# A change to a kernel

A Trainium2 kernel in raw Bass. Each change is traced through the code before it is run; then its result is given, and at the end why.

## The inputs

The reference program's inputs, by name, type and shape:

~~~text
L0_attn_h: float32 [4, 1024, 128]
L0_attn_ln_w: float32 [2, 128]
L0_attn_ln_b: float32 [2, 128]
L0_attn_Wk: float32 [2, 128, 128]
L0_attn_Wv: float32 [2, 128, 128]
L0_attn_Wr: float32 [2, 128, 128]
L0_attn_Wo: float32 [2, 128, 128]
L0_ffn_router_w: float32 [128, 8]
L0_ffn_router_b: float32 [8]
L0_ffn_w_c_fc: float32 [8, 128, 512]
L0_ffn_b_c_fc: float32 [8, 1, 512]
L0_ffn_w_gate: float32 [8, 128, 512]
L0_ffn_b_gate: float32 [8, 1, 512]
L0_ffn_w_c_proj: float32 [8, 512, 128]
L0_ffn_b_c_proj: float32 [8, 1, 128]
~~~

## The kernel

This version passes the check below. Parts that the changes do not touch are left out, as marked.

~~~python
from contextlib import ExitStack
import numpy as np
import concourse.bass as bass
from concourse import mybir
ALU = mybir.AluOpType
ACT = mybir.ActivationFunctionType
AX = mybir.AxisListType
F32 = mybir.dt.float32
F32R = mybir.dt.float32r
BF16 = mybir.dt.bfloat16
U32 = mybir.dt.uint32
P = 128
B, T, L = 4, 1024, 2
TILES = T // P
HT = TILES // 2
HALF = HT * P
QUARTERS = 4
QT = TILES // QUARTERS
E, K, H = 8, 2, 512
HC = H // P
CAP = int(1.2 * K * T // E)
COLS = CAP + CAP % 2
PART = 104
PARTS = 3
SLOTS = PART * PARTS
GROUPS = -(-E * SLOTS // (4 * P))
ROWS = GROUPS * 4 * P
POINTS = E * HC
FAR = float(1 << 20)
EPS = 1e-5
DECAY = 0.95
assert CAP <= COLS <= SLOTS and L == 2 and K == 2
RING = 4
OUT_RING = 3
SLOT_RING = 3
TENSOR_HEAD = [("turn", 0, 0), ("kvr", 0, 0), ("turn", 0, 1), ("kvr", 0, 1), ("out", 0, 0), ("out", 0, 1),
# ... lines 37 to 40 left out
SCALAR_HEAD = [("turned", 0, 0), ("high", 0, 0), ("kr", 0, 0), ("turned", 0, 1), ("high", 1, 0), ("kr", 0, 1),
# ... lines 42 to 45 left out
VECTOR_HEAD = [("stats", 0, 0), ("stats", 0, 1), ("norm", 0, 0), ("norm", 0, 1), ("mix", 0, 0), ("mix", 0, 1),
# ... lines 47 to 53 left out
POOL_HEAD = [("rstd", 0, 0), ("rstd", 0, 1), ("low", 0, 0), ("low", 1, 0), ("rstd", 0, 2), ("rstd", 0, 3),
# ... lines 55 to 59 left out
FILL = {("weights", 0, 0): 12, ("turn", 0, 0): 5, ("kvr", 0, 0): 5, ("kvr", 0, 1): 1, ("turn", 0, 2): 11,
        ("kvr", 0, 2): 4, ("kvr", 0, 3): 1, ("turn", 0, 4): 3, ("turn", 0, 5): 6, ("turn", 1, 2): 9, ("kvr", 1, 2): 2,
        ("kvr", 1, 3): 2, ("slots", 0, 0): 10}
TENSOR_MIX = {9: [("turn", 0)], 10: [("kvr", 0)], 12: [("turn", 1)], 13: [("kvr", 1)], 14: [("out", 0)],
              17: [("out", 1)], 18: [("turn", 2)], 20: [("kvr", 2)], 21: [("turn", 3)], 22: [("kvr", 3)],
              24: [("out", 2)], 26: [("out", 3)]}
TENSOR_ROUTE = {2: [("turn", 4)], 3: [("turn", 5)], 4: [("logits", 0)], 5: [("logits", 1)], 8: [("count", 0)]}
SCALAR_MIX = {9: [("turned", 0)], 10: [("kr", 0)], 12: [("turned", 1)], 13: [("kr", 1)], 19: [("turned", 2)],
              20: [("kr", 2)], 21: [("turned", 3)], 23: [("kr", 3)]}
SCALAR_ROUTE = {2: [("turned", 4)], 4: [("turned", 5)], 6: [("lead", 0)]}
VECTOR_MIX = {6: [("norm", 0)], 9: [("norm", 1)], 11: [("mix", 0)], 14: [("mix", 1)], 15: [("add", 0), ("stats", 2)],
# ... lines 71 to 73 left out
VECTOR_AHEAD = {27: [("stats", 0)], 31: [("stats", 1)]}
VECTOR_ROUTE = {0: [("norm", 4)], 1: [("norm", 5)], 4: [("top", 0)], 5: [("top", 1), ("choice", 0)], 8: [("rows", 0)]}
VECTOR_COMBINE = {10: [("gather_sum", 1, 0)], 13: [("final_norm", 1, 0)], 29: [("gather_sum", 1, 1)],
                  31: [("final_norm", 1, 1)], 3: [("gather_sum", 2, 2)], 6: [("final_norm", 2, 2)],
                  7: [("gather_sum", 2, 3)], 9: [("final_norm", 2, 3)]}
VECTOR_COMBINE_LAST = {3: [("gather_sum", 2, 2)], 6: [("final_norm", 2, 2)], 7: [("gather_sum", 2, 3)],
# ... lines 80 to 82 left out
POOL_MIX = {15: [("rstd", 2)], 17: [("rstd", 3)], 26: [("rstd", 4)], 31: [("rstd", 5)]}
POOL_AHEAD = {28: [("rstd", 0)], 31: [("rstd", 1)]}
POOL_ROUTE = {6: [("shares", 0)]}
SCATTER_FROM = 9
GATHERS = {**{p: (2, 12 + p) for p in range(0, 4)}, **{p: (1, p - 4) for p in range(4, 9)},
           **{p: (1, p - 20) for p in range(25, 32)}}
GATHERS_LAST = {**{p: (2, 12 + p) for p in range(0, 4)}, **{p: (1, p - 4) for p in range(4, 20)}}
POOL_COMBINE = {10: [(1, 0)], 29: [(1, 1)], 3: [(2, 2)], 7: [(2, 3)]}
POOL_COMBINE_LAST = {3: [(2, 2)], 7: [(2, 3)], 10: [(1, 0)], 14: [(1, 1)], 18: [(1, 2)], 22: [(1, 3)]}
OUT_STORES = {0: [(2, 1), (2, 2)], 1: [(2, 3)], 2: [(1, 0)]}
OUT_STORES_LAST = {0: [(2, 1), (2, 2)], 1: [(2, 3)], 2: [(1, 0)], 3: [(1, 1)], 4: [(1, 2)], 5: [(1, 3)]}
PROJECTIONS = ({1: (0,), 2: (1,), 3: (2,)}, {2: (0,), 3: (1, 2)})
SLOT_TURNS = {6: (0, 3), 18: (0, 4), 28: (1, 0), 29: (1, 1), 30: (1, 2)}
VECTOR_TAIL = [("gather_sum", 0), ("gather_sum", 1), ("gather_sum", 2), ("final_norm", 0), ("gather_sum", 3),
               ("final_norm", 1), ("final_norm", 2), ("final_norm", 3)]
def nth(b, per, k):
    return b * per + k
def step(b, n):
    return nth(b, 4, n + 1) if n < 4 else nth(b, 2, n - 3)
def mixed_by(b):
    return 4 * (max(b, 1) + 1)
def banks_between(b):
    return 2 if b < 2 else 1
def stored(b, i):
    return len([c for c in range(E * (b + 1)) if c % OUT_RING == i])
def later(b):
    return b > 0
def time_mix_moe(nc, h, ln_w, ln_b, Wk, Wv, Wr, Wo, router_w, router_b, w_fc, b_fc, w_gate, b_gate,
                 w_proj, b_proj, out):
    with ExitStack() as ctx:
        def sb(name, shape, dt=F32):
            return ctx.enter_context(nc.sbuf_tensor(name, shape, dt))
        def sem(name):
            return ctx.enter_context(nc.semaphore(name))
        ident = sb("ident", [P, P])
        upto = sb("upto", [P, P], BF16)
        ones = sb("ones", [P, P], BF16)
        decay = sb("decay", [P, HALF])
        power = sb("power", [P, HT])
        expert_id = sb("expert_id", [P, TILES * K * E])
        expert_base = sb("expert_base", [P, TILES * K * E])
        lnw_sb = sb("lnw_sb", [P, L])
        lnb_sb = sb("lnb_sb", [P, L])
        w_mix = sb("w_mix", [P, 4 * L, P])
        router_sb = sb("router_sb", [P, E])
        rbias_sb = sb("rbias_sb", [P, E])
        fc_hi = sb("fc_hi", [P, E, H], F32R)
        fc_lo = sb("fc_lo", [P, E, H], F32R)
        gate_hi = sb("gate_hi", [P, E, H], F32R)
        gate_lo = sb("gate_lo", [P, E, H], F32R)
        proj_sb = sb("proj_sb", [P, E, HC, P])
        bfc_sb = sb("bfc_sb", [P, E, HC])
        bgate_sb = sb("bgate_sb", [P, E, HC])
        bproj_sb = sb("bproj_sb", [P, E, P])
# ... lines 137 to 141 left out
        shifted = sb("shifted", [P, 2, 3, TILES])
        rstd = sb("rstd", [P, 2, 3, TILES])
# ... lines 144 to 146 left out
        x_ln = sb("x_ln", [P, RING, TILES, P])
# ... lines 148 to 153 left out
        share = sb("share", [P, RING, TILES, K])
# ... lines 155 to 166 left out
        hidden = sb("hidden", [P, 2, HC, SLOTS])
        o_sb = sb("o_sb", [PART, OUT_RING, PARTS, P])
        picked = sb("picked", [P, TILES, K, P])
        w_raw = picked[:, 0:L * 2, :, :].rearrange("p (w l) k d -> p (w l k) d", l=L)
        w_in = prod[:, :, :, :].rearrange("p r c s -> p r (c s)")[:, :, 0:2 * H]
        y_stats = sb("y_stats", [P, TILES, 6])
        y_moments = sb("y_moments", [P, TILES, 2])
        y_shifted = sb("y_shifted", [P, TILES])
        y_rstd = sb("y_rstd", [P, TILES])
        pair = [[ctx.enter_context(nc.psum_tensor(f"pair{i}{n}", [P, 512], F32)) for n in "gh"] for i in range(2)]
        ps_o = ctx.enter_context(nc.psum_tensor("ps_o", [P, 512], F32))
        bank = [ctx.enter_context(nc.psum_tensor(f"bank{i}", [P, 512], F32)) for i in range(3)]
        def mix_banks(b, n):
            if banks_between(b) == 2 and n % 2:
                return pair[0][0], pair[0][1], pair[1][0]
            return bank
        def out_bank(b, n):
            if b >= 2:
                return bank[1 + n % 2]
            return pair[1][1] if b == 0 and n % 2 else ps_o
        def route_banks(b):
            return (pair[1][1],) * 3 if b == 0 else bank
        def route_turned(b):
            return picked[:, HT:TILES, :, :].rearrange("p j k d -> p (j k d)") if b == 0 else normT
        slot_rows = nc.dram_tensor("slot_rows", [ROWS, P], F32, kind="Internal").ap()
        expert_rows = [nc.dram_tensor(f"expert_rows{i}", [E * SLOTS, P], F32, kind="Internal").ap()
# ... lines 193 to 243 left out
        slots_copied = sem("slots_copied")
        weights_high = sem("weights_high")
        weights_split = sem("weights_split")
        g_made = sem("g_made")
        h_made = sem("h_made")
        g_copied = sem("g_copied")
        prod_made = sem("prod_made")
        hidden_made = sem("hidden_made")
        o_made = sem("o_made")
        o_copied = sem("o_copied")
        o_stored = [sem(f"o_stored{i}") for i in range(OUT_RING)]
        gathered = [sem(f"gathered{q}") for q in range(QUARTERS)]
        part_made = sem("part_made")
        y_made = sem("y_made")
        y_stats_made = sem("y_stats_made")
        y_moments_made = sem("y_moments_made")
        y_shifted_made = sem("y_shifted_made")
        y_rstd_made = sem("y_rstd_made")
        y_normed = sem("y_normed")
        out_stored = [sem(f"out_stored{q}") for q in range(QUARTERS)]
        h_view = h.rearrange("b (j p) d -> b p j d", p=P)
        out_view = out.rearrange("b (j p) d -> b p j d", p=P)
        slot_view = slot_rows.rearrange("(g j p) d -> g p j d", p=P, j=4)
        expert_view = [rows.rearrange("(e i p) d -> e p i d", i=PARTS, p=PART) for rows in expert_rows]
        block = ctx.enter_context(nc.Block())
        @block.sync
        def _(sp):
            def load_x(b):
                if b >= 2:
                    sp.wait_ge(normed_made[1], nth(b - 2, 2, 2))
                sp.dma_start(x_in[:, b % 2, :, :], h_view[b]).then_inc(x_loaded[b % 2], 16)
            def load_expert(e):
                if e >= 2:
                    sp.wait_ge(weights_split, e - 1)
                sp.dma_start(w_in[:, e % 2, 0:H], w_gate[e]).then_inc(expert_weights_in[e % 2], 16)
                sp.dma_start(w_in[:, e % 2, H:2 * H], w_fc[e]).then_inc(expert_weights_in[e % 2], 16)
            def load_slots(b, groups):
                for g in groups:
                    if g == 0:
                        sp.wait_ge(scattered, nth(b, 16 * TILES * K, 16 * TILES * K))
                        if later(b):
                            sp.wait_ge(slots_turned, nth(b - 1, GROUPS, GROUPS))
                        else:
                            sp.wait_ge(rows_zeroed, 16 * GROUPS)
                    elif g >= SLOT_RING:
                        sp.wait_ge(slots_turned, nth(b, GROUPS, g - SLOT_RING + 1))
                    sp.dma_start(slot_x[:, g % SLOT_RING, :, :], slot_view[g]).then_inc(slots_loaded[g], 16)
            def store_expert(b, e):
                if e == 0 and b >= 2:
                    for q in range(QUARTERS):
                        sp.wait_ge(gathered[q], nth(b - 2, 16 * K * QT, 16 * K * QT))
                sp.wait_ge(o_copied, nth(b, E, e + 1))
                i = (b * E + e) % OUT_RING
                sp.dma_start(expert_view[b % 2][e], o_sb[:, i, :, :]).then_inc(o_stored[i], 16)
            def store_out(b, q):
                sp.wait_ge(y_normed, nth(b, QUARTERS, q + 1))
                sp.dma_start(out_view[b][:, QT * q:QT * q + QT, :],
                             picked[:, QT * q:QT * q + QT, 0, :]).then_inc(out_stored[q], 16)
            def period(b):
                for e in range(E):
                    if e == 5 and b + 1 < B:
                        load_slots(b + 1, range(SLOT_RING))
                    store_expert(b, e)
                    if e == 1 and b + 3 < B:
                        load_x(b + 3)
                    for behind, q in (OUT_STORES if b + 1 < B else OUT_STORES_LAST).get(e, ()):
                        if b >= behind:
                            store_out(b - behind, q)
                    if e == 5 and b + 1 < B:
                        load_slots(b + 1, range(SLOT_RING, GROUPS))
            load_x(0)
            for i, w in ((2, Wr), (3, Wo)):
                sp.dma_start(w_raw[:, L * i:L * i + L, :], w.rearrange("l e d -> e l d")).then_inc(mix_weights_in, 16)
            load_expert(0)
            load_expert(1)
            load_x(1)
            sp.dma_start(router_sb[:, :], router_w).then_inc(router_in, 16)
            sp.dma_start(rbias_sb[:, :], router_b.partition_broadcast(P)).then_inc(router_in, 16)
            sp.wait_ge(zeroed, 1)
            for g in range(GROUPS):
                sp.dma_start(slot_view[g], slot_x[:, 0, :, :]).then_inc(rows_zeroed, 16)
            load_expert(2)
            load_expert(3)
            with nc.allow_non_contiguous_dma("per-feature columns"):
                sp.dma_start(bfc_sb[:, :, :], b_fc.rearrange("e a (c p) -> p e (a c)", p=P)).then_inc(small_in, 16)
                sp.dma_start(bgate_sb[:, :, :], b_gate.rearrange("e a (c p) -> p e (a c)", p=P)).then_inc(small_in, 16)
            for e in range(4, E):
                load_expert(e)
            sp.dma_start(bproj_sb[:, :, :], b_proj.rearrange("e a d -> (e a d)").partition_broadcast(P))\
              .then_inc(bproj_in, 16)
            for e in range(E):
                sp.dma_start(proj_sb[:, e, :, :], w_proj[e].rearrange("(c p) d -> p c d", p=P)).then_inc(proj_in, 16)
            load_x(2)
            load_slots(0, range(GROUPS))
            for b in range(B):
                period(b)
            for q in range(QUARTERS):
                store_out(B - 1, q)
            for q in range(QUARTERS):
                sp.wait_ge(out_stored[q], nth(B, 16, 0))
        @block.tensor
        def _(pe):
            def fill(stage, b, n, ps):
                for _ in range(FILL.get((stage, b, n), 0)):
                    nc.tensor.matmul(ps[:, :].rearrange("p (j d) -> p j d", d=P), ones[:, :],
                                     ones[:, :].rearrange("p (o d) -> p o d", o=1).to_broadcast([P, 4, P]),
                                     start=True, stop=True)
            def turn(b, n):
                last = n // 4
                between = banks_between(b)
                if not last and step(b, n) > between:
# ... lines 355 to 371 left out
                for j in range(HT):
                    mm = nc.tensor.transpose(ps[:, P * j:P * j + P], source[:, HT * (n % 2) + j, :], ident[:, :])
                mm.then_inc(turned_ps[last], 1)
            def kvr(b, n):
                half = slice(HALF * (n % 2), HALF * (n % 2) + HALF)
# ... lines 377 to 403 left out
            def out(b, n):
# ... lines 405 to 414 left out
                for j in range(HT):
                    mm = nc.tensor.matmul(out_bank(b, n)[:, P * j:P * j + P],
                                          mixed[:, HALF * (n % 2) + P * j:HALF * (n % 2) + P * j + P],
                                          w_mix[:, 3 * L + n // 2, :], start=True, stop=True)
                mm.then_inc(out_made, 1)
            def logits(b, half):
                pe.wait_ge(router_in, 16 * 2)
# ... lines 422 to 429 left out
                for j in range(HT):
                    t = HT * half + j
                    mm = nc.tensor.matmul(route_banks(b)[2][:, E * t:E * t + E], route_turned(b)[:, P * t:P * t + P],
                                          router_sb[:, :], start=True, stop=True)
                mm.then_inc(logits_made, 1)
            def count(b, _):
                if later(b):
# ... lines 437 to 451 left out
                for j in range(TILES):
                    mm = nc.tensor.matmul(counts[:, :, 1, :], ones[:, :],
                                          chosen[:, j:j + 1, 0, :].to_broadcast([P, TILES, E]),
                                          start=False, stop=(j == TILES - 1), skip_group_check=True)
                mm.then_inc(counts_made, 1)
            stages = {"turn": turn, "kvr": kvr, "out": out, "logits": logits, "count": count}
            def turn_slots(b, g):
                mixed = min(step(b + 1, 3), 4 * B)
                if g == 0:
                    pe.wait_ge(r_copied, mixed)
                    pe.wait_ge(turned_sb[1], step(b, 5))
                if g == 1:
                    pe.wait_ge(k_copied, mixed)
                    pe.wait_ge(x_added, mixed - 1)
                    pe.wait_ge(rows_made, b + 1)
                if g == 2:
                    pe.wait_ge(kv_made, mixed)
                    pe.wait_ge(x_added, mixed)
                    pe.wait_ge(logits_copied, nth(b, 2, 2))
                if g < 2 and later(b):
                    pe.wait_ge(slots_copied, nth(b - 1, GROUPS, 4 + g))
                if g >= 3:
                    pe.wait_ge(slots_copied, nth(b, GROUPS, g - 2))
                if g == 3 and b + 1 < B:
                    pe.wait_ge(turned_sb[1], step(b + 1, 5))
                if g == 4 and b + 1 < B:
                    pe.wait_ge(rows_made, b + 2)
                if g == 4 and b + 2 < B:
                    pe.wait_ge(x_added, step(b + 2, 0))
                fill("slots", b, g, bank[g % 3])
                pe.wait_ge(slots_loaded[g], nth(b, 16, 16))
                for j in range(4):
                    mm = nc.tensor.transpose(bank[g % 3][:, P * j:P * j + P], slot_x[:, g % SLOT_RING, j, :],
                                             ident[:, :])
                mm.then_inc(slots_turned, 1)
            def hidden_pair(b, e, j):
                c = e * HC + j
                cols = slice(e * SLOTS, e * SLOTS + COLS)
                chunk = slice(P * j, P * j + P)
                if j == 0:
                    pe.wait_ge(slots_copied, nth(b, GROUPS, (e * SLOTS + COLS - 1) // (4 * P) + 1))
                    if not later(b):
                        pe.wait_ge(weights_split, e + 1)
# ... lines 495 to 500 left out
                for which, (hi, lo, made) in enumerate(((gate_hi, gate_lo, g_made), (fc_hi, fc_lo, h_made))):
                    ps = pair[c % 2][which][:, 0:COLS]
                    nc.tensor.matmul(ps, hi[:, e, chunk], slotT_hi[:, cols], start=True, stop=False)
                    nc.tensor.matmul(ps, hi[:, e, chunk], slotT_lo[:, cols], start=False, stop=False)
                    nc.tensor.matmul(ps, lo[:, e, chunk], slotT_hi[:, cols], start=False, stop=True).then_inc(made, 1)
            def project(b, e, part):
                if part == 0:
                    pe.wait_ge(hidden_made, nth(b, 2 * E, 2 * e + 2))
                    if e or later(b):
                        pe.wait_ge(o_copied, nth(b, E, e))
                if not later(b) and e == 0 and part == 0:
                    pe.wait_ge(proj_in, 16 * E)
                    pe.wait_ge(x_added, step(1, 3))
                for c in range(HC):
                    mm = nc.tensor.matmul(ps_o[0:PART, P * part:P * part + P],
                                          hidden[:, e % 2, c, PART * part:PART * part + PART], proj_sb[:, e, c, :],
                                          start=(c == 0), stop=(c == HC - 1))
                if part == PARTS - 1:
                    mm.then_inc(o_made, 1)
            def period(b):
                for point in range(POINTS):
                    e, j = divmod(point, HC)
                    hidden_pair(b, e, j)
                    if b + 1 < B:
                        for name, n in TENSOR_ROUTE.get(point, ()):
                            stages[name](b + 1, n)
                    if e > 0:
                        for part in PROJECTIONS[b + 2 < B].get(j, ()):
                            project(b, e - 1, part)
                    if point == 1 and b > 0:
                        for part in range(PARTS):
                            project(b - 1, E - 1, part)
                    if point in SLOT_TURNS:
                        ahead, g = SLOT_TURNS[point]
                        if b + ahead < B:
                            turn_slots(b + ahead, g)
                    if b + 2 < B:
                        for name, n in TENSOR_MIX.get(point, ()):
                            stages[name](b + 2, n)
            pe.wait_ge(consts_made, 6)
            fill("weights", 0, 0, ps_o)
            pe.wait_ge(mix_weights_in, 16 * 4)
            for i in range(4 * L):
                mm = nc.tensor.transpose(pair[0][i // 4][:, P * (i % 4):P * (i % 4) + P], w_raw[:, i, :], ident[:, :])
            mm.then_inc(weights_turned, 1)
            for name, b, n in TENSOR_HEAD:
                stages[name](b, n)
            for g in range(3):
                turn_slots(0, g)
            for b in range(B):
                period(b)
            for part in range(PARTS):
                project(B - 1, E - 1, part)
        @block.scalar
        def _(act):
            def turned(b, n):
                half = n % 2
                last = n // 4
                act.wait_ge(turned_ps[last], step(b, n))
                if last and later(b):
                    act.wait_ge(r_made, mixed_by(b) - 1 + half)
                elif not last and step(b, n) > 2:
                    act.wait_ge(r_made, step(b, n) - 2)
                if n < 2 and b >= 2:
                    act.wait_ge(logits_made, nth(b - 1, 2, half + 1))
                if last and not later(b):
                    act.wait_ge(weights_turned, 1)
                tokens = slice(HALF * half, HALF * half + HALF)
                if not last:
                    nc.scalar.activation(normT[:, tokens], mix_banks(b, n)[0][:, :], ACT.Identity,
                                         bias=lnb_sb[:, n // 2:n // 2 + 1],
                                         scale=lnw_sb[:, n // 2:n // 2 + 1]).then_inc(turned_sb[0], 1)
                else:
                    nc.scalar.activation(route_turned(b)[:, tokens], route_banks(b)[0][:, :], ACT.Copy)\
                      .then_inc(turned_sb[1], 1)
# ... lines 576 to 590 left out
            def lead(b, _):
                act.wait_ge(gap_made, nth(b, 1, 1))
                if later(b):
                    act.wait_ge(share_made, nth(b - 1, 1, 1))
                nc.scalar.activation(gap_t[:, :], gap[:, :], ACT.Tanh, scale=0.5).then_inc(gap_turned, 1)
            stages = {"turned": turned, "kr": kr, "lead": lead}
            def copy_slots(b, g):
                act.wait_ge(slots_turned, nth(b, GROUPS, g + 1))
                if later(b):
                    act.wait_ge(h_made, nth(b - 1, POINTS, HC * min(E, (4 * P * (g + 1) - 1) // SLOTS + 1)))
                nc.scalar.activation(slotT_hi[:, 4 * P * g:4 * P * g + 4 * P], bank[g % 3][:, :], ACT.Copy)\
                  .then_inc(slots_high, 1)
            def high(e, _):
                act.wait_ge(expert_weights_in[e % 2], 32 * (e // 2 + 1))
                nc.scalar.activation(gate_hi[:, e, :], w_in[:, e % 2, 0:H], ACT.Copy)
                nc.scalar.activation(fc_hi[:, e, :], w_in[:, e % 2, H:2 * H], ACT.Copy).then_inc(weights_high, 1)
            def gate_copy(b, e, j):
                c = e * HC + j
                act.wait_ge(g_made, nth(b, POINTS, c + 1))
                if c == 0 and not later(b):
                    act.wait_ge(small_in, 16 * 2)
                if c >= 2 or later(b):
                    act.wait_ge(prod_made, nth(b, POINTS, c - 1))
                nc.scalar.activation(gate_s[:, c % 2, :], pair[c % 2][0][:, 0:COLS], ACT.Identity,
                                     bias=bgate_sb[:, e, j:j + 1]).then_inc(g_copied, 1)
            def silu(b, e, i):
                act.wait_ge(prod_made, nth(b, POINTS, e * HC + 2 * i + 2))
                if e >= 2 or later(b):
                    act.wait_ge(o_made, nth(b, E, e - 1))
                nc.scalar.activation(hidden[:, e % 2, 2 * i:2 * i + 2, 0:COLS], prod[:, e % 2, 2 * i:2 * i + 2, :],
                                     ACT.Silu).then_inc(hidden_made, 1)
            stages["high"] = high
            def period(b):
                for point in range(POINTS):
                    e, j = divmod(point, HC)
                    gate_copy(b, e, j)
                    if j == 0 and e > 0:
                        silu(b, e - 1, 1)
                    if point == 0 and b > 0:
                        silu(b - 1, E - 1, 1)
                    if j == 2:
                        silu(b, e, 0)
                    if b + 1 < B:
                        for name, n in SCALAR_ROUTE.get(point, ()):
                            stages[name](b + 1, n)
                    if point in SLOT_TURNS:
                        ahead, g = SLOT_TURNS[point]
                        if b + ahead < B:
                            copy_slots(b + ahead, g)
                    if b + 2 < B:
                        for name, n in SCALAR_MIX.get(point, ()):
                            stages[name](b + 2, n)
# ... lines 643 to 663 left out
        def _(dve):
            def source_of(b, n):
                return (x_in, x_mid, x_in)[n // 2][:, b % 2, :, :]
# ... lines 667 to 682 left out
            def norm_of(b, n):
# ... lines 684 to 688 left out
                if last and b >= RING:
                    dve.wait_ge(y_made, nth(b - RING, QUARTERS, QUARTERS))
                dve.wait_ge(moments_made[last], step(b, n))
                dst = x_ln[:, b % RING, :, :] if last else normed
# ... lines 693 to 696 left out
            def skip_sum(b, _):
                dve.wait_ge(x_added, step(b, 1))
                dve.wait_ge(normed_made[0], step(b, 1))
                nc.vector.tensor_tensor(x_in[:, b % 2, :, :], x_in[:, b % 2, :, :], x_mid[:, b % 2, :, :], ALU.add)\
                  .then_inc(skip_made, 1)
            def mix(b, n):
# ... lines 703 to 716 left out
                nc.vector.scalar_tensor_tensor(mixed[:, lo:hi], mixed[:, lo:hi], 1.0, kv_sb[:, lo:hi],
                                               ALU.add, ALU.mult).then_inc(mixed_made, 1)
            def add(b, n):
                layer, half = divmod(n, 2)
                tiles = slice(HT * half, HT * half + HT)
# ... lines 722 to 733 left out
            def slots_low(b, g):
                cols = slice(4 * P * g, 4 * P * g + 4 * P)
                dve.wait_ge(slots_high, nth(b, GROUPS, g + 1))
                nc.vector.tensor_tensor(slotT_lo[:, cols], bank[g % 3][:, :], slotT_hi[:, cols].bitcast(F32),
                                        ALU.subtract).then_inc(slots_copied, 1)
            def top(b, half):
                tiles = range(HT * half, HT * half + HT)
                dve.wait_ge(router_in, 16 * 2)
                dve.wait_ge(logits_made, nth(b, 2, half + 1 if later(b) else 2))
                if later(b):
                    dve.wait_ge(top_index_made, nth(b - 1, 2, half + 1))
                nc.vector.tensor_tensor(logit[:, HT * half:HT * half + HT, :],
                                        route_banks(b)[2][:, HT * E * half:HT * E * half + HT * E]
                                        .rearrange("p (j e) -> p j e", e=E),
                                        rbias_sb[:, :].rearrange("p (o e) -> p o e", o=1).to_broadcast([P, HT, E]),
                                        ALU.add).then_inc(logits_copied, 1)
                dve.wait_ge(logits_copied, nth(b, 2, half + 1))
                if later(b):
# ... lines 752 to 781 left out
            def rows(b, _):
# ... lines 783 to 786 left out
                nc.vector.scalar_tensor_tensor(row_in[:, :], counts, float(CAP), expert_base[:, :],
                                               ALU.min, ALU.add).then_inc(rows_step, 1)
                nc.vector.tensor_scalar(row_far[:, :], counts, float(CAP), FAR, ALU.is_gt, ALU.mult)\
                  .then_inc(rows_step, 1)
                dve.wait_ge(rows_step, nth(b, 5, 2))
                nc.vector.tensor_tensor(row_both[:, 0, :, :], row_in[:, :].rearrange("p (c e) -> p c e", e=E),
                                        picks, ALU.mult).then_inc(rows_step, 1)
                nc.vector.tensor_tensor(row_far[:, :], row_far[:, :], row_in[:, :], ALU.add).then_inc(rows_step, 1)
                dve.wait_ge(rows_step, nth(b, 5, 4))
                nc.vector.tensor_tensor(row_both[:, 1, :, :], row_far[:, :].rearrange("p (c e) -> p c e", e=E),
                                        picks, ALU.mult).then_inc(rows_step, 1)
                dve.wait_ge(rows_step, nth(b, 5, 5))
                nc.vector.tensor_reduce(row_f[:, :, :].rearrange("p w c -> p (w c)"),
# ... lines 800 to 802 left out
                if b >= RING:
                    for q in range(QUARTERS):
                        dve.wait_ge(gathered[q], nth(b - RING, 16 * K * QT, 16 * K * QT))
                if later(b):
                    dve.wait_ge(scattered, nth(b - 1, 16 * TILES * K, 16 * TILES * K))
                nc.vector.tensor_copy(row_from[:, b % RING, :], row_f[:, 0, :])
                nc.vector.tensor_copy(row_to[:, :], row_f[:, 1, :]).then_inc(rows_made, 1)
            stages = {"stats": stats_of, "norm": norm_of, "mix": mix, "skip_sum": skip_sum, "add": add, "top": top,
                      "choice": choice, "rows": rows}
            def gather_sum(b, q):
                dve.wait_ge(gathered[q], nth(b, 16 * K * QT, 16 * K * QT))
                dve.wait_ge(share_made, nth(b, 1, 1))
                for j in range(QT * q, QT * q + QT):
                    i = nc.vector.scalar_tensor_tensor(picked[:, j, 0, :], picked[:, j, 0, :],
                                                       share[:, b % RING, j, 0:1],
                                                       x_ln[:, b % RING, j, :], ALU.mult, ALU.add)
                i.then_inc(part_made, 1)
                dve.wait_ge(part_made, nth(b, QUARTERS, q + 1))
                for j in range(QT * q, QT * q + QT):
                    i = nc.vector.scalar_tensor_tensor(picked[:, j, 1, :], picked[:, j, 1, :],
                                                       share[:, b % RING, j, 1:2],
                                                       picked[:, j, 0, :], ALU.mult, ALU.add)
                i.then_inc(y_made, 1)
                dve.wait_ge(y_made, nth(b, QUARTERS, q + 1))
                for j in range(QT * q, QT * q + QT):
                    i = nc.vector.bn_stats(y_stats[:, j, :], picked[:, j, 1, :])
                i.then_inc(y_stats_made, 1)
                dve.wait_ge(y_stats_made, nth(b, QUARTERS, q + 1))
                for j in range(QT * q, QT * q + QT):
                    i = nc.vector.bn_aggr(y_moments[:, j, :], y_stats[:, j, :])
                i.then_inc(y_moments_made, 1)
            def final_norm(b, q):
                dve.wait_ge(y_rstd_made, nth(b, QUARTERS, q + 1))
                dve.wait_ge(y_moments_made, nth(b, QUARTERS, q + 1))
                for j in range(QT * q, QT * q + QT):
                    i = nc.vector.tensor_scalar(picked[:, j, 0, :], picked[:, j, 1, :], y_moments[:, j, 0:1],
                                                y_rstd[:, j:j + 1], ALU.subtract, ALU.mult)
                i.then_inc(y_normed, 1)
            combine_stages = {"gather_sum": gather_sum, "final_norm": final_norm}
            def product(b, e, j):
                c = e * HC + j
                dve.wait_ge(h_made, nth(b, POINTS, c + 1))
                dve.wait_ge(g_copied, nth(b, POINTS, c + 1))
                if c == 0 and not later(b):
                    dve.wait_ge(weights_split, E)
                if j == 0 and (e >= 2 or later(b)):
                    dve.wait_ge(hidden_made, nth(b, 2 * E, 2 * e - 2))
                nc.vector.scalar_tensor_tensor(prod[:, e % 2, j, :], pair[c % 2][1][:, 0:COLS], bfc_sb[:, e, j:j + 1],
                                               gate_s[:, c % 2, :], ALU.add, ALU.mult).then_inc(prod_made, 1)
            def copy_out(b, e):
                dve.wait_ge(o_made, nth(b, E, e + 1))
                dve.wait_ge(bproj_in, 16)
                c = b * E + e
                if c >= OUT_RING:
                    dve.wait_ge(o_stored[c % OUT_RING], 16 * (c // OUT_RING))
                nc.vector.tensor_tensor(o_sb[:, c % OUT_RING, :, :],
                                        ps_o[0:PART, 0:PARTS * P].rearrange("p (i d) -> p i d", d=P),
                                        bproj_sb[0:PART, e:e + 1, :].to_broadcast([PART, PARTS, P]), ALU.add)\
                  .then_inc(o_copied, 1)
            def period(b):
                for point in range(POINTS):
                    e, j = divmod(point, HC)
                    if j == 0 and e > 1:
                        copy_out(b, e - 2)
                    if point in (0, 2) and b > 0:
                        copy_out(b - 1, E - 2 + point // 2)
                    product(b, e, j)
                    if point in SLOT_TURNS:
                        ahead, g = SLOT_TURNS[point]
                        if b + ahead < B:
                            slots_low(b + ahead, g)
                    for name, behind, q in (VECTOR_COMBINE if b + 1 < B else VECTOR_COMBINE_LAST).get(point, ()):
                        if b >= behind:
                            combine_stages[name](b - behind, q)
                    if b + 1 < B:
                        for name, n in VECTOR_ROUTE.get(point, ()):
                            stages[name](b + 1, n)
                    if b + 2 < B:
                        for name, n in VECTOR_MIX.get(point, ()):
                            stages[name](b + 2, n)
                    if b + 3 < B:
                        for name, n in VECTOR_AHEAD.get(point, ()):
                            stages[name](b + 3, n)
            nc.vector.memset(decay[:, :], DECAY).then_inc(vector_consts, 1)
            nc.vector.memset(hidden[:, :, :, :], 0.0).then_inc(vector_consts, 1)
            dve.wait_ge(vector_consts, 2)
            for name, b, n in VECTOR_HEAD:
                stages[name](b, n)
            for g in range(3):
                slots_low(0, g)
            for b in range(B):
                period(b)
            copy_out(B - 1, E - 2)
            copy_out(B - 1, E - 1)
            for name, q in VECTOR_TAIL:
                combine_stages[name](B - 1, q)
        @block.gpsimd
        def _(pool):
            def rstd_of(b, n):
                norm, half = divmod(n, 2)
                r, last = b % 2, n // 4
                tiles = slice(HT * half, HT * half + HT)
                pool.wait_ge(moments_made[last], step(b, n))
                nc.gpsimd.tensor_scalar(shifted[:, r, norm, tiles],
                                        moments[:, r, norm, tiles, 1:2].rearrange("p j o -> p (j o)"),
                                        EPS, None, ALU.add).then_inc(shifted_made[last], 1)
                pool.wait_ge(shifted_made[last], step(b, n))
                nc.gpsimd.tensor_tensor(rstd[:, r, norm, tiles], shifted[:, r, norm, tiles], power[:, :], ALU.pow)\
                  .then_inc(rstd_made[last], 1)
            def shares(b, _):
                pool.wait_ge(gap_turned, nth(b, 1, 1))
                if b >= RING:
                    pool.wait_ge(y_made, nth(b - RING, QUARTERS, QUARTERS))
                nc.gpsimd.tensor_scalar(share[:, b % RING, :, 0:1].rearrange("p j o -> p (j o)"), gap_t[:, :], 0.5, 0.5,
                                        ALU.mult, ALU.add)
                nc.gpsimd.tensor_scalar(share[:, b % RING, :, 1:2].rearrange("p j o -> p (j o)"), gap_t[:, :],
                                        -0.5, 0.5, ALU.mult, ALU.add).then_inc(share_made, 1)
            def scatter(b, c):
                if c == 0:
                    pool.wait_ge(rows_made, nth(b, 1, 1))
                    pool.wait_ge(normed_made[1], step(b, 5))
                    if later(b):
                        for g in range(GROUPS):
                            pool.wait_ge(slots_loaded[g], nth(b - 1, 16, 16))
                    else:
                        pool.wait_ge(rows_zeroed, 16 * GROUPS)
                nc.gpsimd.indirect_dma_start(
                    out=slot_rows, out_offset=bass.IndirectOffsetOnAxis(ap=row_to[:, c:c + 1], axis=0),
                    in_=x_ln[:, b % RING, c // K, :], in_offset=None, bounds_check=ROWS - 1, oob_is_err=False)\
                  .then_inc(scattered, 16)
            def scatter_tile(b, j):
                for c in range(K * j, K * j + K):
                    scatter(b, c)
            def low(e, _):
                pool.wait_ge(weights_high, e + 1)
                nc.gpsimd.tensor_tensor(gate_lo[:, e, :], w_in[:, e % 2, 0:H], gate_hi[:, e, :].bitcast(F32),
                                        ALU.subtract)
                nc.gpsimd.tensor_tensor(fc_lo[:, e, :], w_in[:, e % 2, H:2 * H], fc_hi[:, e, :].bitcast(F32),
                                        ALU.subtract).then_inc(weights_split, 1)
            stages = {"low": low, "rstd": rstd_of, "shares": shares, "scatter": scatter_tile}
            def gather(b, c):
                j, k = divmod(c, K)
                q = j // QT
                if c == 0:
                    for i in range(OUT_RING):
                        pool.wait_ge(o_stored[i], 16 * stored(b, i))
                    if not later(b):
                        pool.wait_ge(weights_turned, 1)
                        pool.wait_ge(logits_made, 2)
                if later(b) and c % (K * QT) == 0:
                    pool.wait_ge(out_stored[q], nth(b, 16, 0))
                nc.gpsimd.indirect_dma_start(
                    out=picked[:, j, k, :], out_offset=None, in_=expert_rows[b % 2],
                    in_offset=bass.IndirectOffsetOnAxis(ap=row_from[:, b % RING, c:c + 1], axis=0),
                    bounds_check=E * SLOTS - 1, oob_is_err=False).then_inc(gathered[q], 16)
            def final_rstd(b, q):
                tiles = slice(QT * q, QT * q + QT)
                pool.wait_ge(y_moments_made, nth(b, QUARTERS, q + 1))
                if later(b):
                    pool.wait_ge(y_normed, nth(b, QUARTERS, 0))
                nc.gpsimd.tensor_scalar(y_shifted[:, tiles],
                                        y_moments[:, tiles, 1:2].rearrange("p j o -> p (j o)"),
                                        EPS, None, ALU.add).then_inc(y_shifted_made, 1)
                pool.wait_ge(y_shifted_made, nth(b, QUARTERS, q + 1))
                nc.gpsimd.tensor_tensor(y_rstd[:, tiles], y_shifted[:, tiles], power[:, 0:QT], ALU.pow)\
                  .then_inc(y_rstd_made, 1)
            def pace(b, point):
                if nth(b, POINTS, point):
                    pool.wait_ge(prod_made, nth(b, POINTS, point))
            def period(b):
                gathers, rstds = (GATHERS, POOL_COMBINE) if b + 1 < B else (GATHERS_LAST, POOL_COMBINE_LAST)
                for point in range(POINTS):
                    if point in gathers and b >= gathers[point][0]:
                        pace(b, point)
                        gather(b - gathers[point][0], gathers[point][1])
                    if b + 1 < B and 0 <= point - SCATTER_FROM < K * TILES:
                        pace(b, point)
                        scatter(b + 1, point - SCATTER_FROM)
                    for behind, q in rstds.get(point, ()):
                        if b >= behind:
                            final_rstd(b - behind, q)
                    if b + 1 < B:
                        for name, n in POOL_ROUTE.get(point, ()):
                            stages[name](b + 1, n)
                    if b + 2 < B:
                        for name, n in POOL_MIX.get(point, ()):
                            stages[name](b + 2, n)
                    if b + 3 < B:
                        for name, n in POOL_AHEAD.get(point, ()):
                            stages[name](b + 3, n)
            nc.gpsimd.memset(slot_x[:, 0, :, :], 0.0).then_inc(zeroed, 1)
            nc.gpsimd.memset(ident[:, :], 0.0).then_inc(pool_consts, 1)
            nc.gpsimd.memset(ones[:, :], 1.0).then_inc(consts_made, 1)
            nc.gpsimd.memset(power[:, :], -0.5).then_inc(consts_made, 1)
            nc.gpsimd.memset(upto[:, :], 1.0).then_inc(pool_consts, 1)
            pool.wait_ge(pool_consts, 2)
            nc.gpsimd.affine_select(out=ident[:, :], in_=ident[:, :], compare_op=ALU.not_equal, fill=1.0, base=0,
                                    pattern=[[-1, P]], channel_multiplier=1).then_inc(consts_made, 1)
            nc.gpsimd.affine_select(out=upto[:, :], in_=upto[:, :], compare_op=ALU.is_ge, fill=0.0, base=0,
                                    pattern=[[1, P]], channel_multiplier=-1).then_inc(consts_made, 1)
            nc.gpsimd.iota(expert_id[:, :], pattern=[[0, TILES * K], [1, E]], base=0, channel_multiplier=0,
                           allow_small_or_imprecise_dtypes=True).then_inc(consts_made, 1)
            nc.gpsimd.iota(expert_base[:, :], pattern=[[0, TILES * K], [SLOTS, E]], base=-1, channel_multiplier=0,
                           allow_small_or_imprecise_dtypes=True).then_inc(consts_made, 1)
            pool.wait_ge(consts_made, 6)
            for name, b, n in POOL_HEAD:
                stages[name](b, n)
            for b in range(B):
                period(b)
            for c in range(K * TILES):
                gather(B - 1, c)
            for q in range(QUARTERS):
                final_rstd(B - 1, q)
_INPUTS = ["L0_attn_h", "L0_attn_ln_w", "L0_attn_ln_b", "L0_attn_Wk", "L0_attn_Wv", "L0_attn_Wr", "L0_attn_Wo",
           "L0_ffn_router_w", "L0_ffn_router_b", "L0_ffn_w_c_fc", "L0_ffn_b_c_fc", "L0_ffn_w_gate",
           "L0_ffn_b_gate", "L0_ffn_w_c_proj", "L0_ffn_b_c_proj"]
def kernel(**inputs):
    import concourse.bacc as bacc
    from concourse.bass_utils import run_bass_kernel_spmd
    nc = bacc.Bacc("TRN2", target_bir_lowering=False, num_devices=1)
    arrays, args = {}, []
    for name in _INPUTS:
        a = np.ascontiguousarray(inputs[name])
        arrays[f"in_{name}"] = a
        args.append(nc.dram_tensor(f"in_{name}", a.shape, mybir.dt.from_np(a.dtype), kind="ExternalInput").ap())
    args.append(nc.dram_tensor("out_0", (B, T, P), F32, kind="ExternalOutput").ap())
# ... lines 1029 to 1032 left out
~~~

## The check

Each version is built for the chip and then run in the instruction-level simulator with its race detector on. The run must end, and the outputs must be finite and agree with the reference within bounds. A version can fail by a data race, a semaphore race, a deadlock, NaN or inf, wrong values, a read of memory that it has not written, or a refusal by the build. The simulator fills memory that was never written with NaN and refuses most reads of bytes that still belong to an earlier tile. The race detector takes semaphore waits and drains, with what follows from them, as order. Queue order serves between TensorE's matmuls and transposes, except in the row-tile case below; on another engine it does not order a compute instruction's write after an earlier compute instruction's read, whatever the distance. It also counts as data races, when nothing orders them, two engines on one PSUM bank and 32-partition quadrant, reads included; two matmuls from different row tiles of one tiling mode into one bank and quadrant; and two Pool instructions in which different Q7 cores both read or both write the same 16 partitions, the cores being counted from each operand's start partition. A wait on an engine's compute instruction covers its earlier compute instructions. Most reads of SBUF or PSUM bytes last written under another tensor's name are refused, padding included.

## Change 1, to the kernel above

~~~diff
--- before.py
+++ after.py
@@ -93,8 +93,6 @@
 OUT_STORES_LAST = {0: [(2, 1), (2, 2)], 1: [(2, 3)], 2: [(1, 0)], 3: [(1, 1)], 4: [(1, 2)], 5: [(1, 3)]}
 PROJECTIONS = ({1: (0,), 2: (1,), 3: (2,)}, {2: (0,), 3: (1, 2)})
 SLOT_TURNS = {6: (0, 3), 18: (0, 4), 28: (1, 0), 29: (1, 1), 30: (1, 2)}
-VECTOR_TAIL = [("gather_sum", 0), ("gather_sum", 1), ("gather_sum", 2), ("final_norm", 0), ("gather_sum", 3),
-               ("final_norm", 1), ("final_norm", 2), ("final_norm", 3)]
 def nth(b, per, k):
     return b * per + k
 def step(b, n):
@@ -118,7 +116,7 @@
         upto = sb("upto", [P, P], BF16)
         ones = sb("ones", [P, P], BF16)
         decay = sb("decay", [P, HALF])
-        power = sb("power", [P, HT])
+        power = sb("power", [P, TILES])
         expert_id = sb("expert_id", [P, TILES * K * E])
         expert_base = sb("expert_base", [P, TILES * K * E])
         lnw_sb = sb("lnw_sb", [P, L])
@@ -253,6 +251,9 @@
         o_copied = sem("o_copied")
         o_stored = [sem(f"o_stored{i}") for i in range(OUT_RING)]
         gathered = [sem(f"gathered{q}") for q in range(QUARTERS)]
+        gathered_tile = [sem(f"gathered_tile{j}") for j in range(QT)]
+        stored_part = sem("stored_part")
+        tile_step = sem("tile_step")
         part_made = sem("part_made")
         y_made = sem("y_made")
         y_stats_made = sem("y_stats_made")
@@ -292,8 +293,13 @@
                 if e == 0 and b >= 2:
                     for q in range(QUARTERS):
                         sp.wait_ge(gathered[q], nth(b - 2, 16 * K * QT, 16 * K * QT))
+                i = (b * E + e) % OUT_RING
+                if b + 1 == B and e + 1 == E:
+                    for part in range(PARTS):
+                        sp.wait_ge(o_copied, nth(b, E, e + 1 + part))
+                        sp.dma_start(expert_view[b % 2][e][:, part, :], o_sb[:, i, part, :]).then_inc(stored_part, 16)
+                    return
                 sp.wait_ge(o_copied, nth(b, E, e + 1))
-                i = (b * E + e) % OUT_RING
                 sp.dma_start(expert_view[b % 2][e], o_sb[:, i, :, :]).then_inc(o_stored[i], 16)
             def store_out(b, q):
                 sp.wait_ge(y_normed, nth(b, QUARTERS, q + 1))
@@ -337,8 +343,9 @@
             load_slots(0, range(GROUPS))
             for b in range(B):
                 period(b)
-            for q in range(QUARTERS):
+            for q in range(QUARTERS - 1):
                 store_out(B - 1, q)
+            store_out(B - 1, QUARTERS - 1)
             for q in range(QUARTERS):
                 sp.wait_ge(out_stored[q], nth(B, 16, 0))
         @block.tensor
@@ -517,6 +524,18 @@
                                           start=(c == 0), stop=(c == HC - 1))
                 if part == PARTS - 1:
                     mm.then_inc(o_made, 1)
+            def project_last():
+                b, e = B - 1, E - 1
+                pe.wait_ge(o_copied, nth(b, E, e))
+                for c in range(HC):
+                    if c % 2 == 0:
+                        pe.wait_ge(hidden_made, nth(b, 2 * E, 2 * e + 1 + c // 2))
+                    for part in range(PARTS):
+                        mm = nc.tensor.matmul(ps_o[0:PART, P * part:P * part + P],
+                                              hidden[:, e % 2, c, PART * part:PART * part + PART], proj_sb[:, e, c, :],
+                                              start=(c == 0 and part == 0), stop=(c == HC - 1), skip_group_check=True)
+                        if c == HC - 1:
+                            mm.then_inc(o_made, 1)
             def period(b):
                 for point in range(POINTS):
                     e, j = divmod(point, HC)
@@ -549,8 +568,7 @@
                 turn_slots(0, g)
             for b in range(B):
                 period(b)
-            for part in range(PARTS):
-                project(B - 1, E - 1, part)
+            project_last()
         @block.scalar
         def _(act):
             def turned(b, n):
@@ -859,6 +877,29 @@
                                         ps_o[0:PART, 0:PARTS * P].rearrange("p (i d) -> p i d", d=P),
                                         bproj_sb[0:PART, e:e + 1, :].to_broadcast([PART, PARTS, P]), ALU.add)\
                   .then_inc(o_copied, 1)
+            def copy_last():
+                b, e = B - 1, E - 1
+                c = b * E + e
+                for part in range(PARTS):
+                    dve.wait_ge(o_made, nth(b, E, e + 1 + part))
+                    if part == 0:
+                        dve.wait_ge(o_stored[c % OUT_RING], 16 * (c // OUT_RING))
+                    nc.vector.tensor_tensor(o_sb[:, c % OUT_RING, part, :], ps_o[0:PART, P * part:P * part + P],
+                                            bproj_sb[0:PART, e, :], ALU.add).then_inc(o_copied, 1)
+            def gather_sum_tiles(b, q):
+                for n in range(QT):
+                    j = QT * q + n
+                    dve.wait_ge(gathered_tile[n], 16 * K)
+                    nc.vector.scalar_tensor_tensor(picked[:, j, 0, :], picked[:, j, 0, :], share[:, b % RING, j, 0:1],
+                                                   x_ln[:, b % RING, j, :], ALU.mult, ALU.add).then_inc(tile_step, 1)
+                    dve.wait_ge(tile_step, 3 * n + 1)
+                    nc.vector.scalar_tensor_tensor(picked[:, j, 1, :], picked[:, j, 1, :], share[:, b % RING, j, 1:2],
+                                                   picked[:, j, 0, :], ALU.mult, ALU.add).then_inc(tile_step, 1)
+                    dve.wait_ge(tile_step, 3 * n + 2)
+                    nc.vector.bn_stats(y_stats[:, j, :], picked[:, j, 1, :]).then_inc(tile_step, 1)
+                    dve.wait_ge(tile_step, 3 * n + 3)
+                    i = nc.vector.bn_aggr(y_moments[:, j, :], y_stats[:, j, :])
+                i.then_inc(y_moments_made, 1)
             def period(b):
                 for point in range(POINTS):
                     e, j = divmod(point, HC)
@@ -893,9 +934,12 @@
             for b in range(B):
                 period(b)
             copy_out(B - 1, E - 2)
-            copy_out(B - 1, E - 1)
-            for name, q in VECTOR_TAIL:
-                combine_stages[name](B - 1, q)
+            copy_last()
+            for q in range(QUARTERS - 1):
+                gather_sum(B - 1, q)
+            gather_sum_tiles(B - 1, QUARTERS - 1)
+            for q in range(QUARTERS):
+                final_norm(B - 1, q)
         @block.gpsimd
         def _(pool):
             def rstd_of(b, n):
@@ -907,7 +951,7 @@
                                         moments[:, r, norm, tiles, 1:2].rearrange("p j o -> p (j o)"),
                                         EPS, None, ALU.add).then_inc(shifted_made[last], 1)
                 pool.wait_ge(shifted_made[last], step(b, n))
-                nc.gpsimd.tensor_tensor(rstd[:, r, norm, tiles], shifted[:, r, norm, tiles], power[:, :], ALU.pow)\
+                nc.gpsimd.tensor_tensor(rstd[:, r, norm, tiles], shifted[:, r, norm, tiles], power[:, 0:HT], ALU.pow)\
                   .then_inc(rstd_made[last], 1)
             def shares(b, _):
                 pool.wait_ge(gap_turned, nth(b, 1, 1))
@@ -945,7 +989,9 @@
                 q = j // QT
                 if c == 0:
                     for i in range(OUT_RING):
-                        pool.wait_ge(o_stored[i], 16 * stored(b, i))
+                        pool.wait_ge(o_stored[i], 16 * (stored(b, i) - (b + 1 == B and (B * E - 1) % OUT_RING == i)))
+                    if b + 1 == B:
+                        pool.wait_ge(stored_part, 16 * PARTS)
                     if not later(b):
                         pool.wait_ge(weights_turned, 1)
                         pool.wait_ge(logits_made, 2)
@@ -954,18 +1000,19 @@
                 nc.gpsimd.indirect_dma_start(
                     out=picked[:, j, k, :], out_offset=None, in_=expert_rows[b % 2],
                     in_offset=bass.IndirectOffsetOnAxis(ap=row_from[:, b % RING, c:c + 1], axis=0),
-                    bounds_check=E * SLOTS - 1, oob_is_err=False).then_inc(gathered[q], 16)
-            def final_rstd(b, q):
-                tiles = slice(QT * q, QT * q + QT)
-                pool.wait_ge(y_moments_made, nth(b, QUARTERS, q + 1))
+                    bounds_check=E * SLOTS - 1, oob_is_err=False)\
+                  .then_inc(gathered_tile[j % QT] if b + 1 == B and q + 1 == QUARTERS else gathered[q], 16)
+            def final_rstd(b, q, quarters=1):
+                tiles = slice(QT * q, QT * (q + quarters))
+                pool.wait_ge(y_moments_made, nth(b, QUARTERS, q + quarters))
                 if later(b):
                     pool.wait_ge(y_normed, nth(b, QUARTERS, 0))
                 nc.gpsimd.tensor_scalar(y_shifted[:, tiles],
                                         y_moments[:, tiles, 1:2].rearrange("p j o -> p (j o)"),
                                         EPS, None, ALU.add).then_inc(y_shifted_made, 1)
-                pool.wait_ge(y_shifted_made, nth(b, QUARTERS, q + 1))
-                nc.gpsimd.tensor_tensor(y_rstd[:, tiles], y_shifted[:, tiles], power[:, 0:QT], ALU.pow)\
-                  .then_inc(y_rstd_made, 1)
+                pool.wait_ge(y_shifted_made, nth(b, QUARTERS, q + 1) if quarters == 1 and q + 1 < QUARTERS or b + 1 < B else nth(b, QUARTERS, 1 if quarters > 1 else 2))
+                nc.gpsimd.tensor_tensor(y_rstd[:, tiles], y_shifted[:, tiles], power[:, 0:QT * quarters], ALU.pow)\
+                  .then_inc(y_rstd_made, quarters)
             def pace(b, point):
                 if nth(b, POINTS, point):
                     pool.wait_ge(prod_made, nth(b, POINTS, point))
@@ -1011,8 +1058,8 @@
                 period(b)
             for c in range(K * TILES):
                 gather(B - 1, c)
-            for q in range(QUARTERS):
-                final_rstd(B - 1, q)
+            final_rstd(B - 1, 0, QUARTERS - 1)
+            final_rstd(B - 1, QUARTERS - 1)
 _INPUTS = ["L0_attn_h", "L0_attn_ln_w", "L0_attn_ln_b", "L0_attn_Wk", "L0_attn_Wv", "L0_attn_Wr", "L0_attn_Wo",
            "L0_ffn_router_w", "L0_ffn_router_b", "L0_ffn_w_c_fc", "L0_ffn_b_c_fc", "L0_ffn_w_gate",
            "L0_ffn_b_gate", "L0_ffn_w_c_proj", "L0_ffn_b_c_proj"]
~~~

### Trace

1. The hunks, in order.
- `VECTOR_TAIL` is removed.
- `power` grows from [P, 4] to [P, 8].
- New semaphores: `gathered_tile[0..1]` (QT = 2), `stored_part`, `tile_step`.
- `store_expert`: for b=3, e=7, three part stores from `o_sb[:, i, part, :]`, each waiting on `o_copied` and incrementing `stored_part`.
- Sync tail: the fourth `store_out` moves out of the loop.
- `project_last`: 12 matmuls into `ps_o`, c outer and part inner; waits on `o_copied` and `hidden_made`; three `o_made` increments. It replaces the three `project` calls.
- `copy_last`: three Vector reads of `ps_o` into `o_sb`, waiting on `o_made` and `o_stored`. `gather_sum_tiles`: `picked`, `y_stats`, `y_moments`, `tile_step`.
- Vector tail reordered.
- `rstd_of` reads `power[:, 0:HT]`.
- `gather`: lowered `o_stored` wait, new `stored_part` wait, last quarter goes to `gathered_tile`.
- `final_rstd` takes `quarters`; the Pool tail calls it twice.

2. `power`. `memset(power[:, :], -0.5)` covers all 8 columns. `rstd_of` reads 0:4 and `final_rstd(3, 0, 3)` reads 0:6, against 6 tiles in `slice(0, 6)`. Shapes agree and all bytes are written; growth is 16 bytes a partition.

3. Waits at the head of `project_last` (b=3, e=7). `o_copied >= nth(3, 8, 7) = 31`. Expert c brings `o_copied` to c+1, so 31 is `copy_out(3, 6)`, the last earlier read of `ps_o`. The bank is free before the first matmul. `hidden_made`: c=0 waits `48 + 14 + 1 = 63`, c=2 waits 64. `silu(b, e, i)` writes `hidden[:, e % 2, 2i:2i+2]` and is count 16b+2e+i+1, so 63 is i=0 (chunks 0, 1) and 64 is i=1 (chunks 2, 3). The Scalar tail that issues the last `silu` is left out. The printed counts match the chunks read.

4. Accumulation flags. Is `start=(c == 0 and part == 0)` enough for three groups in one bank? The Trainium skill, "PSUM — Partial Sum Buffer", states that a first matmul clears the written-bits of the whole bank on the quadrants it writes, and that later groups on disjoint columns may go without the flag and overwrite. The output `0:PART` = 104 partitions touches all four quadrants. c=0, part 0 clears the bank; parts 1 and 2 at columns 128:256 and 256:384 find clear bits and overwrite; c=1..3 add. The sums come out right.

5. `o_made` against `copy_last`. Before `project_last`, `o_made` = 31. At c=3 the matmuls run part 0, 1, 2 with `mm.then_inc(o_made, 1)` each, giving 32, 33, 34. `copy_last` waits `nth(3, 8, 8 + part)` = 32, 33, 34. Each part's own columns are complete when read.

6. Do two engines meet on one bank? `ps_o` is [P, 512] fp32, 2 KiB a partition, one bank. At `o_made` = 32 the Vector engine issues `tensor_tensor(o_sb[:, 1, 0, :], ps_o[0:104, 0:128], ...)`. The two remaining matmuls (c=3, parts 1 and 2) write `ps_o[0:104, 128:256]` and `[0:104, 256:384]`, the same bank and the same four quadrants.
- Does TensorE wait for the read? Its only waits in `project_last` are `o_copied >= 31` and `hidden_made` 63 and 64, all passed before c=3. No wait on `o_copied` 32.
- Does the read wait for them? Its waits are `o_made >= 32`, which covers matmuls up to c=3 part 0 only, and `o_stored[1] >= 16 * (31 // 3) = 160`, the store of expert 28, which is far earlier.
- In the passing code `o_made` was incremented only at `part == PARTS - 1`, after every write to the bank; that cover is gone here.
The same skill page states that different columns of one bank and quadrant still collide, and the check counts two engines on one bank and quadrant as a data race. The part 0 read is unordered with matmuls part 1 and 2; the part 1 read (wait 33) is unordered with matmul part 2. This is a race in the wait structure, whatever the timing.

7. `copy_last` operands. One PSUM input, `bproj_sb[0:104, 7, :]` [104, 128] from SBUF, output in SBUF: legal. The `bproj_in` wait is absent, but `copy_out(3, 6)` just before holds it on the same engine. Slot 31 % 3 = 1 is freed by `o_stored[1] >= 160`: stores with c % 3 == 1 below 31 are 1, 4, ..., 28, ten of them.

8. Part stores. `o_copied` goes 32, 33, 34 and `store_expert(3, 7)` waits `24 + 8 + part` = 32, 33, 34. `expert_view[1][7][:, part, :]` is [104, 128] and matches the source. `stored_part` is waited only at the full 48. In `gather(3, 0)`: `stored(3, i)` = 11, 11, 10; (32−1) % 3 = 1, so the waits are 176, 160, 160. Actual whole stores: slot 0 has 0..30, eleven; slot 1 ten; slot 2 has 2..29, ten. All three can be met and are full counts.

9. Gathers of batch 3, all in the Pool tail. q=3 is c=12..15: j=6 goes to `gathered_tile[0]`, j=7 to `gathered_tile[1]`, two DMAs each, 32 = `16 * K`. `gathered[3]` stops at 192; later waits on it are for b−2 ≤ 1 and `gather_sum(2, 3)` at 192. Nothing waits for 256. The `out_stored[q]` wait at c=12 remains and protects `picked`.

10. `gather_sum_tiles`. `tile_step` runs 1, 2, 3 for n=0 and 4, 5, 6 for n=1, matching `3n+1..3n+3`. The `share_made` wait is dropped but `gather_sum(3, 0)` passed it earlier on the engine. `part_made`, `y_made` and `y_stats_made` stop at 15; `y_made` waits need b ≥ RING = 4 and never occur. `y_moments_made` reaches 16 on the last `bn_aggr`, which covers j=6's. Overwrites of `y_stats` and `y_moments` from batch 2 follow from the gathers' wait on `out_stored[3]`, which follows `y_normed`.

11. `final_rstd`. For b<3 the `or b + 1 < B` arm keeps the old count. Call (3, 0, 3): `y_moments_made >= 15`; the condition is false, so `y_shifted_made >= 13`, which is 12+1; `y_rstd_made` jumps from 12 to 15. Call (3, 3): moments 16; `q + 1 < QUARTERS` is false, so the wait is 14; `y_rstd_made` becomes 16. `final_norm` waits 13, 14, 15, 16: the first three are met by one increment of 3, from a single instruction. Whether the builder accepts a compute increment of 3 is not settled by the printed lines; the overview of the Trainium skill gives 1 as the increment for compute semaphores. This is a possible refusal or semaphore complaint, not a shown one.

12. Deadlock? Vector runs all four sums before any `final_norm`; Pool needs only moments 15 and 16 and `y_normed >= 12`. Sync stores wait `y_normed` 13..16, and `out_stored` reaches 64 each. No cycle appears.

13. Weighing. Counts, shapes and accumulation flags close. The certain fault is step 6: Vector reads `ps_o` after `o_made` 32 while two matmuls still write that bank, with no wait in either direction. It precedes the jump of `y_rstd_made` in the run. A build refusal of the increment of 3 would come earlier but is only possible. The forecast is a data race, a PSUM bank conflict on `ps_o`.

Verdict before the run: it fails with a data race (chance of passing: 4 in 100).

### Result

The version failed with a data race.

~~~text
PsumBankConflict: PSUM bank conflict (core 0): DVE READ(ps_o) and the earlier PE WRITE(ps_o) both use PSUM bank 4, partitions 0-31, and nothing orders them: the earlier instruction is PE instruction #1643 and engine DVE is only synchronized with PE instructions through #1641.
Prior Instruction I-2382 :  PE Matmult out=[dt.float32@ps_o_set+256:[[512, 104], [1, 128]]] in=[dt.float32@proj_sb_set+3968:[[4096, 128], [1, 128]], dt.float32@hidden_set+2392:[[2496, 128], [1, 104]]] start_tensor_calc=False stop_tensor_calc=True tile_size=(128, 128) tile_position=(0, 0)  update:S[o_made]++1
Current Instruction I-4843 : DVE TensorTensor wait:S[o_stored1]>=160 out=[dt.float32@o_sb_set+384:[[1152, 104], [1, 128]]] in=[dt.float32@ps_o_set:[[512, 104], [1, 128]], dt.float32@bproj_sb_set+896:[[1024, 104], [1, 128]]] op=AluOpType.add  update:S[o_copied]++1
~~~

## Trying a fix

Step 6 found this. The message's part 2 matmul (`ps_o` +256, PE #1643) is unordered with the part 0 read, covered only to #1641. The first read must wait for all three final matmuls, `o_made` 34; part-wise copies and stores remain.

~~~diff
--- before.py
+++ after.py
@@ -882,5 +882,5 @@
                 c = b * E + e
                 for part in range(PARTS):
-                    dve.wait_ge(o_made, nth(b, E, e + 1 + part))
+                    dve.wait_ge(o_made, nth(b, E, e + PARTS))
                     if part == 0:
                         dve.wait_ge(o_stored[c % OUT_RING], 16 * (c // OUT_RING))
~~~

`o_made` is 31 before `project_last` and rises to 34 at its last matmul, so every `copy_last` read follows every write to `ps_o`, and the wait can be met. TensorE never waits for these copies, so no cycle arises. The first fault may have hidden another in the tail: the increment of 3 on `y_rstd_made`, or the lowered gather waits. The build evidently accepted the increment, and the recounted waits close. Chance of passing: 90 in 100.

The patched version passed the check.

The run confirms that the `e + PARTS` wait closes the fault, and that the increment of 3 on `y_rstd_made` builds and runs; the patched version was not run on a chip. It is a cure: each read of the bank must be ordered against each write to it in the same quadrants, and here every write now comes before every read. It gives up copying part 0 during the last two matmuls and part 1 during the last one, while keeping part-wise copies and stores. The increments to 32 and 33 no longer release a copy. The other hunks passed together.

## Why change 1 failed

The rule that decides is in the message and in the Trainium skill, "PSUM — Partial Sum Buffer": two engines must be kept apart per bank and quadrant, and disjoint columns do not help. Before the change, `if part == PARTS - 1` held `o_made` back until the last write of `project`. On a chip, that skill page gives a collision error (status 1004) and mostly wrong data for the reader where the accesses overlap; for this kernel that is not run.

The trace in hindsight. Step 6 decided it, naming the part 0 read against the two remaining matmuls; the message reports one of them.

Step 10 is false in "`y_made` waits need b ≥ RING = 4 and never occur": `gather_sum` waits on `y_made` each call, at 13, 14 and 15 for batch 3. These are met, so nothing followed from it.

The doubt of step 11 about a refusal is settled: the patched version keeps `then_inc(y_rstd_made, quarters)` and passed. It also keeps the flags of step 4. Step 3 rested on the left-out Scalar tail, and said so.

To carry over. When a PSUM evacuation is split into column pieces with an increment per piece, check whether later matmuls still write the same bank and quadrant after the first increment. If they do, each read must be ordered against each of those matmuls: either it waits for the matmul, or the matmul waits for it. A piece in another bank, or in other quadrants of the bank, needs no such order.
